# A change to a kernel

A Trainium2 kernel in raw Bass. Each change is traced through the code before it is run; then its result is given, and at the end why.

## The inputs

From the reference program:

~~~python
kernel_name = 'mk_recurrent_d2_jaxref_r8_695a0a'
~~~

The reference program's inputs, by name, type and shape:

~~~text
L0_attn_x: float32 [8, 512, 128]
L0_attn_Wq: float32 [128, 128]
L0_attn_Wk: float32 [128, 128]
L0_attn_Wv: float32 [128, 128]
L0_attn_Wo: float32 [128, 128]
L0_attn_bo: float32 [128]
L0_attn_gamma: float32 [128]
L0_attn_beta: float32 [128]
L0_ffn_router_w: float32 [8, 128]
L0_ffn_w1: float32 [8, 512, 128]
L0_ffn_b1: float32 [8, 512]
L0_ffn_w2: float32 [8, 128, 512]
L0_ffn_b2: float32 [8, 128]
L1_attn_Wqkv: float32 [384, 128]
L1_attn_bqkv: float32 [384]
L1_attn_Wd: float32 [128, 128]
L1_attn_bd: float32 [128]
L1_ffn_w_g: float32 [128, 8]
L1_ffn_c_fc: float32 [8, 128, 512]
L1_ffn_c_proj: float32 [8, 512, 128]
~~~

## The kernel

This version passes the check below. Parts that the changes do not touch are left out, as marked.

~~~python
from contextlib import ExitStack
from itertools import count
import concourse.bass as bass
import numpy as np
from concourse import mybir
P = 128
B, L, D = 8, 512, 128
T = B * L
NT = T // P
LT = L // P
E, H = 8, 512
HC = H // P
NH = 16
# ... lines 14 to 22 stand in the diff
ROWS = len(K_PARTS) * HD
EPS = 1e-5
BIG = -2.0 ** 100
F32 = mybir.dt.float32
BF16 = mybir.dt.bfloat16
# ... lines 28 to 30 left out
AX_X = mybir.AxisListType.X
STAGES = count()
class Chain:
    def __init__(self, eng, sem):
        self.eng, self.sem, self.n = eng, sem, 0
    def __call__(self, ins):
        self.n += 1
        ins.then_inc(self.sem, 1)
        self.eng.wait_ge(self.sem, self.n)
def tensors(nc, ctx):
    sems, stage = [], next(STAGES)
    def sb(name, shape, dt=F32):
        return ctx.enter_context(nc.sbuf_tensor(name, shape, dt))
    def sem(name):
        sems.append(nc.alloc_semaphore(f"{name}_{stage}"))
        return sems[-1]
# ... lines 47 to 52 left out
def normalise(nc, name, x_dram, x, xn, xnT, ident, bank):
    G = LT
    with ExitStack() as ctx:
        sb, sem = tensors(nc, ctx)
# ... lines 57 to 60 left out
        dve_done, xn_ready = sem(name + "dve_done"), sem(name + "xn_ready")
        turned, copied = sem(name + "turned"), sem(name + "copied")
        var_ready, std_ready = sem(name + "var_ready"), sem(name + "std_ready")
        block = ctx.enter_context(nc.Block())
        @block.sync
        def _(sp):
            if x_dram is not None:
                for g in range(B):
                    sp.dma_start(x[:, g * G:(g + 1) * G, :],
                                 x_dram[g].rearrange("(t p) d -> p t d", p=P)).then_inc(x_in[g], 16)
        @block.vector
        def _(dve):
            link = Chain(dve, dve_done)
            for g in range(B):
                s = slice(g * G, (g + 1) * G)
# ... lines 76 to 83 left out
                nc.vector.tensor_scalar(rstd[:, s], mv[:, s, 1], EPS, None, ALU.add).then_inc(var_ready, 1)
            for g in range(B):
                dve.wait_ge(std_ready, g + 1)
                s = slice(g * G, (g + 1) * G)
                link(nc.vector.reciprocal(rstd[:, s], rstd[:, s]))
                for t in range(g * G, (g + 1) * G):
                    last = nc.vector.tensor_scalar(xn[:, t, :], x[:, t, :], mv[:, t, 0:1], rstd[:, t:t + 1],
                                                   ALU.subtract, ALU.mult)
                last.then_inc(xn_ready, 1)
        @block.tensor
        def _(pe):
            for g in range(B):
                pe.wait_ge(xn_ready, g + 1)
                if g >= 2:
                    pe.wait_ge(copied, g - 1)
                for t in range(G):
                    last = nc.tensor.transpose(bank[g % 2][:, t * P:(t + 1) * P], xn[:, g * G + t, :], ident[:, :])
                last.then_inc(turned, 1)
        @block.scalar
        def _(act):
            for g in range(B):
                act.wait_ge(var_ready, g + 1)
                nc.scalar.activation(rstd[:, g * G:(g + 1) * G], rstd[:, g * G:(g + 1) * G], ACT.Sqrt).then_inc(std_ready, 1)
            for g in range(B):
                act.wait_ge(turned, g + 1)
                nc.scalar.copy(xnT[:, g * L:(g + 1) * L], bank[g % 2][:, :]).then_inc(copied, 1)
def linear_attention(nc, xn, xnT, s, w, ident, bank):
    with ExitStack() as ctx:
        sb, sem = tensors(nc, ctx)
        wk, wqv, wo = sb("wk", [P, D]), sb("wqv", [P, 2, D]), sb("wo", [P, D])
        rows = sb("rows", [P, 3, D])
# ... lines 115 to 127 left out
        out_mm, out_read, dve_done = sem("out_mm"), sem("out_read"), sem("attn_dve_done")
        block = ctx.enter_context(nc.Block())
        ps_k, ps_qv, ps_kT, ps_qT, ps_c, ps_o = bank[0], (bank[1], bank[2]), bank[3], bank[4], bank[5], bank[6]
        @block.sync
        def _(sp):
            for dst, src in ((wk[:, :], w["Wk"]), (wqv[:, 0, :], w["Wq"]), (wqv[:, 1, :], w["Wv"]), (wo[:, :], w["Wo"])):
                sp.dma_start(dst, src).then_inc(w_in, 16)
            for i, n in enumerate(("bo", "gamma", "beta")):
                sp.dma_start(rows[:, i, :], w[n].rearrange("(a d) -> a d", a=1).broadcast_to([P, D])).then_inc(w_in, 16)
# ... lines 137 to 185 left out
        def _(act):
            for b in range(B):
# ... lines 188 to 191 left out
                nc.scalar.activation(ek[:, :], ps_k[:, :], ACT.Exp, bias=neg_kmax[:, 0:1],
                                     accum_out=ksum[:, 0:1]).then_inc(k_exp, 1)
# ... lines 194 to 211 left out
                nc.scalar.copy(eqT[:, :], ps_qT[:, :]).then_inc(q_copied, 1)
# ... lines 213 to 215 left out
        def _(dve):
            link = Chain(dve, dve_done)
            def row(i):
                return rows[:, i:i + 1, :].broadcast_to([P, LT, D])
            def maxima(b):
                dve.wait_ge(k_mm, b + 1)
                nc.vector.tensor_reduce(neg_kmax[:, :], ps_k[:, :], AX_X, ALU.max, negate=True).then_inc(k_max, 1)
# ... lines 223 to 230 left out
            for b in range(B):
# ... lines 232 to 247 left out
                nc.vector.tensor_scalar(cw[:, :], ps_c[:, P:2 * P], rk[:, 0:1], float(D) ** -0.5, ALU.mult,
                                        ALU.mult).then_inc(cw_copied, 1)
# ... lines 250 to 264 left out
            nc.vector.tensor_scalar(rstd[:, :], mv[:, :, 1], EPS, None, ALU.add).then_inc(var_ready, 1)
# ... lines 266 to 275 left out
def gate(nc, name, xnT, wg_dram, capacity, cwT_dram, const, bank):
    with ExitStack() as ctx:
        sb, sem = tensors(nc, ctx)
# ... lines 279 to 290 left out
        before = sb(name + "before", [P, 2, E, NT])
        w_in, logits_mm, oh_ready = sem(name + "w_in"), sem(name + "logits_mm"), sem(name + "oh_ready")
        gap_ready, gap_exp, dve_done = sem(name + "gap_ready"), sem(name + "gap_exp"), sem(name + "dve_done")
        ranks_mm, cw_ready, cw_turned = sem(name + "ranks_mm"), sem(name + "cw_ready"), sem(name + "cw_turned")
        cw_copied, cw_out = sem(name + "cw_copied"), sem(name + "cw_out")
        block = ctx.enter_context(nc.Block())
        iota8, ones, upper, ident = const["iota8"], const["ones"], const["upper"], const["ident"]
        @block.sync
        def _(sp):
            sp.dma_start(wg[:, :], wg_dram).then_inc(w_in, 16)
            sp.wait_ge(cw_copied, 1)
            for h in range(2):
                sp.dma_start(cwT_dram.rearrange("(h e) (t p) -> h (e t) p", h=2, p=P)[h],
                             cwT[:, h, :]).then_inc(cw_out, 16)
            sp.wait_ge(cw_out, 32)
# ... lines 306 to 323 left out
        def _(act):
            act.wait_ge(gap_ready, 1)
            nc.scalar.activation(gap[:, :], gap[:, :], ACT.Exp).then_inc(gap_exp, 1)
        @block.vector
        def _(dve):
# ... lines 329 to 365 left out
            nc.vector.tensor_tensor(cw[:, :, :], cw[:, :, :], cw2[:, :, :], ALU.add).then_inc(cw_ready, 1)
            dve.wait_ge(cw_turned, 1)
            nc.vector.tensor_copy(cwT[:, :, :].rearrange("p h q -> p (h q)"), bank[3][:, 0:2 * P]).then_inc(cw_copied, 1)
def experts(nc, name, xnT, acc, w1_dram, w2_dram, b1_dram, b2_dram, cwT_dram, bank):
    NC = T // L
    with ExitStack() as ctx:
        sb, sem = tensors(nc, ctx)
# ... lines 373 to 379 left out
        term = sb(name + "term", [P, 2, L])
        w_in = [sem(f"{name}w_in{i}") for i in range(2)]
        b2_in, up_mm, gelu_done = sem(name + "b2_in"), sem(name + "up_mm"), sem(name + "gelu_done")
        down_mm, term_done, acc_done = sem(name + "down_mm"), sem(name + "term_done"), sem(name + "acc_done")
        bias_mm, acc_set = sem(name + "bias_mm"), sem(name + "acc_set")
        block = ctx.enter_context(nc.Block())
# ... lines 386 to 389 left out
        def _(sp):
            def load(pair, i):
# ... lines 392 to 396 left out
                sp.dma_start(cwb[i][:, :], cwT_dram[bass.ds(e, 1), :].broadcast_to([P, T])).then_inc(w_in[i], 16)
# ... lines 398 to 402 left out
            with sp.Fori(1, E // 2) as pair:
                for i in range(2):
                    sp.wait_ge(down_mm, (pair * 2 + i - 1) * NC)
                    sp.wait_ge(term_done, (pair * 2 + i - 1) * NC)
                    load(pair, i)
        @block.tensor
        def _(pe):
            def up(pair, i, c, first):
                k = (pair * 2 + i) * NC + c
                if c == 0:
                    landed(pe, i, pair)
                for hc in range(HC):
                    if not first:
                        pe.wait_ge(gelu_done, k * HC + (hc + 1 - HC))
                    nc.tensor.matmul(bank[hc][:, :], w1[i][:, hc * P:(hc + 1) * P], xnT[:, c * L:(c + 1) * L],
                                     start=True, stop=True).then_inc(up_mm, 1)
            def down(pair, i, c, first):
                k = (pair * 2 + i) * NC + c
                pe.wait_ge(gelu_done, k * HC + HC)
                if not first:
                    pe.wait_ge(term_done, k - 1)
                for hc in range(HC):
                    last = nc.tensor.matmul(bank[4 + c % 2][:, :], w2[i][:, hc, :], h[c % 2][:, hc, :],
                                            start=(hc == 0), stop=(hc == HC - 1))
                last.then_inc(down_mm, 1)
            def step(pair, i, c, peeled):
# ... lines 429 to 449 left out
            down(E // 2 - 1, 1, NC - 1, False)
        @block.scalar
        def _(act):
            def step(pair, i, c, first):
                k = (pair * 2 + i) * NC + c
                if c == 0 and b1_dram is not None:
                    landed(act, i, pair)
                if not first:
# ... lines 458 to 462 left out
            for i in range(2):
                for c in range(NC):
                    step(0, i, c, i == 0 and c < 2)
            with act.Fori(1, E // 2) as pair:
                for i in range(2):
                    for c in range(NC):
                        step(pair, i, c, False)
        @block.vector
        def _(dve):
            def weigh(pair, i, c, first):
                k = (pair * 2 + i) * NC + c
                if c == 0:
                    landed(dve, i, pair)
                if not first:
                    dve.wait_ge(acc_done, k - 1)
                dve.wait_ge(down_mm, k + 1)
                nc.vector.tensor_tensor(term[:, c % 2, :], bank[4 + c % 2][:, :], cwb[i][:, c * L:(c + 1) * L],
                                        ALU.mult).then_inc(term_done, 1)
            def add(pair, i, c):
                k = (pair * 2 + i) * NC + c
                dve.wait_ge(term_done, k + 1)
                nc.vector.tensor_tensor(acc[:, c * L:(c + 1) * L], acc[:, c * L:(c + 1) * L], term[:, c % 2, :],
                                        ALU.add).then_inc(acc_done, 1)
            def step(pair, i, c, peeled):
                weigh(pair, i, c, peeled and i == 0 and c < 2)
                if c:
                    add(pair, i, c - 1)
                elif i:
                    add(pair, 0, NC - 1)
                elif not peeled:
                    add(pair - 1, 1, NC - 1)
            if b2_dram is None:
                nc.vector.memset(acc[:, :], 0.0).then_inc(acc_set, NC)
            for c in range(NC if b2_dram is not None else 0):
                dve.wait_ge(bias_mm, c + 1)
                nc.vector.tensor_copy(acc[:, c * L:(c + 1) * L], bank[6 + c % 2][:, :]).then_inc(acc_set, 1)
            dve.wait_ge(acc_set, NC)
            for i in range(2):
                for c in range(NC):
                    step(0, i, c, True)
            with dve.Fori(1, E // 2) as pair:
                for i in range(2):
                    for c in range(NC):
                        step(pair, i, c, False)
            add(E // 2 - 1, 1, NC - 1)
class ExpertSteps:
    NC = T // L
    def __init__(self, nc, sb, sem, xnT, acc, w1_dram, w2_dram, cwT_dram, hidden, up_banks, down_bank):
# ... lines 511 to 516 left out
        self.term = sb("step_term", [P, 2, L])
# ... lines 518 to 520 left out
        self.term_done, self.acc_done = sem("step_term"), sem("step_acc")
    def load_expert(self, sp, e):
        if e >= 2:
            sp.wait_ge(self.down_mm, (e - 1) * self.NC)
        sp.dma_start(self.w1[e % 2][:, :], self.w1_dram[e]).then_inc(self.w_in[e % 2], 16)
        sp.dma_start(self.w2[e % 2][:, :, :], self.w2_dram[e].rearrange("(c p) d -> p c d", p=P)).then_inc(self.w_in[e % 2], 16)
    def load_weights(self, sp, k):
        e, c = divmod(k, self.NC)
        if k >= 2:
            sp.wait_ge(self.term_done, k - 1)
        sp.dma_start(self.cwb[k % 2][:, :], self.cwT_dram[e:e + 1, c * L:(c + 1) * L].broadcast_to([P, L])).then_inc(self.cw_in[k % 2], 16)
    def up(self, pe, k):
        e, c = divmod(k, self.NC)
        pe.wait_ge(self.w_in[e % 2], 32 * (e // 2 + 1))
        for hc in range(HC):
            if k >= 1:
                pe.wait_ge(self.gelu_done, (k - 1) * HC + hc + 1)
            self.nc.tensor.matmul(self.up_banks[hc][:, :], self.w1[e % 2][:, hc * P:(hc + 1) * P],
                                  self.xnT[:, c * L:(c + 1) * L], start=True, stop=True).then_inc(self.up_mm, 1)
    def down(self, pe, k):
        e = k // self.NC
        pe.wait_ge(self.gelu_done, (k + 1) * HC)
        if k >= 1:
            pe.wait_ge(self.term_done, k)
        for hc in range(HC):
            last = self.nc.tensor.matmul(self.down_bank[:, :], self.w2[e % 2][:, hc, :], self.h[k % 2][:, hc, :],
                                         start=(hc == 0), stop=(hc == HC - 1))
        last.then_inc(self.down_mm, 1)
    def gelu(self, act, k):
        if k >= 2:
            act.wait_ge(self.down_mm, k - 1)
        for hc in range(HC):
            act.wait_ge(self.up_mm, k * HC + hc + 1)
            self.nc.scalar.activation(self.h[k % 2][:, hc, :], self.up_banks[hc][:, :], ACT.Gelu).then_inc(self.gelu_done, 1)
    def weigh(self, dve, k):
        c = k % self.NC
        dve.wait_ge(self.cw_in[k % 2], 16 * (k // 2 + 1))
        if k >= self.NC + 2:
            dve.wait_ge(self.acc_done, k - self.NC - 1)
# ... lines 560 to 574 stand in the diff
        g = sb(name + "g", [P, 2, LT, P])
        turned, silu_done, prod_done, done = sem(name + "turned"), sem(name + "silu"), sem(name + "prod"), sem(name + "done")
        stored = sem(name + "stored")
        block = ctx.enter_context(nc.Block())
        @block.tensor
        def _(pe):
            for b in range(B):
                if b >= 2:
                    pe.wait_ge(silu_done, b - 1)
                for t in range(LT):
                    last = nc.tensor.transpose(bank[b % 2][:, t * P:(t + 1) * P],
                                               acc[:, (b * LT + t) * P:(b * LT + t + 1) * P], ident[:, :])
                last.then_inc(turned, 1)
        @block.scalar
        def _(act):
            for b in range(B):
                act.wait_ge(turned, b + 1)
                if b >= 2:
                    act.wait_ge(done, b - 1)
                nc.scalar.activation(g[:, b % 2, :, :].rearrange("p t d -> p (t d)"), bank[b % 2][:, :],
                                     ACT.Silu).then_inc(silu_done, 1)
        @block.vector
        def _(dve):
            for b in range(B):
                ts = slice(b * LT, (b + 1) * LT)
                dve.wait_ge(silu_done, b + 1)
                nc.vector.tensor_tensor(g[:, b % 2, :, :], g[:, b % 2, :, :], s[:, ts, :], ALU.mult).then_inc(prod_done, 1)
                dve.wait_ge(prod_done, b + 1)
                nc.vector.tensor_tensor(out[:, ts, :], g[:, b % 2, :, :], x[:, ts, :], ALU.add).then_inc(done, 1)
        @block.sync
        def _(sp):
            if out_dram is not None:
                for b in range(B):
                    sp.wait_ge(done, b + 1)
                    sp.dma_start(out_dram[b].rearrange("(t p) d -> p t d", p=P),
                                 out[:, b * LT:(b + 1) * LT, :]).then_inc(stored, 16)
                sp.wait_ge(stored, 16 * B)
def project_qkv(nc, xnT, w, k_stack, q_stack, vT_dram, v_heads):
    bank = w["bank"]
    with ExitStack() as ctx:
        sb, sem = tensors(nc, ctx)
# ... lines 616 to 618 left out
        part = sb("rot_part", [P, 2, L])
# ... lines 620 to 627 left out
        block = ctx.enter_context(nc.Block())
        PER_ROW = 16 * 4 * len(K_PARTS)
        @block.sync
        def _(sp):
# ... lines 632 to 635 left out
            for b in range(B):
                sp.wait_ge(v_done, b + 1)
                sp.dma_start(vT_dram[:, b * L:(b + 1) * L], v[:, b % 2, :]).then_inc(v_out[b % 2], 16)
                for i, (stack, parts) in enumerate(((q_stack, Q_PARTS), (k_stack, K_PARTS))):
                    sp.wait_ge(split_done, 2 * b + i + 1)
                    for term, p in enumerate(parts):
                        for hh in range(2):
                            sp.dma_start(stack[b, hh, term * HD:(term + 1) * HD].rearrange("d s t -> (d s) t"),
# ... lines 644 to 646 left out
            for b in range(B):
                sp.dma_start(v_heads[b * NH:(b + 1) * NH, :, :],
                             vT_dram.rearrange("(h d) (b t) -> b h d t", h=NH, b=B)[b]).then_inc(v_in, 16)
# ... lines 650 to 653 left out
        def _(pe):
            pe.wait_ge(w_in, 64)
            for b in range(B):
                rhs = xnT[:, b * L:(b + 1) * L]
                if b >= 1:
                    pe.wait_ge(rotated, 2 * b)
                    pe.wait_ge(v_done, b)
                for i in range(5):
                    lhsT = wT[:, i * D:(i + 1) * D] if i < 3 else wsT[:, (i - 3) * D:(i - 2) * D]
                    nc.tensor.matmul(bank[i][:, :], lhsT, rhs, start=True, stop=True).then_inc(mm, 1)
        @block.scalar
        def _(act):
            act.wait_ge(w_in, 64)
            for b in range(B):
# ... lines 668 to 673 left out
                for i in range(2):
                    act.wait_ge(rotated, 2 * b + i + 1)
                    nc.scalar.copy(split[:, i, b % 2, 0, :], qk[:, i, b % 2, :]).then_inc(hi_done, 1)
                for i in range(2):
                    act.wait_ge(rest_done, 2 * b + i + 1)
                    nc.scalar.copy(split[:, i, b % 2, 1, :], rest[:, i, b % 2, :]).then_inc(mid_done, 1)
        @block.vector
        def _(dve):
            dve.wait_ge(w_in, 64)
            for b in range(B):
                dve.wait_ge(mm, 5 * b + 5)
                for i in range(2):
                    d = qk[:, i, b % 2, :]
                    nc.vector.scalar_tensor_tensor(out=d, in0=bank[i][:, :], scalar=bias[:, i:i + 1], in1=rot[:, 0, :],
                                                   op0=ALU.add, op1=ALU.mult)
                    if b or i:
                        dve.wait_ge(rotated, 2 * b + i)
                    nc.vector.scalar_tensor_tensor(out=part[:, i, :], in0=bank[3 + i][:, :], scalar=bias[:, 3 + i:4 + i],
                                                   in1=rot[:, 1, :], op0=ALU.add, op1=ALU.mult).then_inc(part_done, 1)
                    dve.wait_ge(part_done, 2 * b + i + 1)
                    nc.vector.tensor_tensor(d, d, part[:, i, :], ALU.add).then_inc(rotated, 1)
# ... lines 695 to 699 left out
                    dve.wait_ge(mid_done, 2 * b + i + 1)
                    nc.vector.tensor_tensor(split[:, i, b % 2, 2, :], rest[:, i, b % 2, :], split[:, i, b % 2, 1, :],
                                            ALU.subtract).then_inc(split_done, 1)
def solve_attention(nc, A, xnT, acc, w, k_stack, q_stack, max_dram, sum_dram, a_dram):
    bank, big, ident = w["bank"], w["big"], w["ident"]
# ... lines 705 to 716 stand in the diff
        Eoff = shared[:, 0:4 * 3 * 2 * P].rearrange("p (n j h q) -> p n j h q", n=4, j=3, h=2)
        RT = shared[:, 4 * 3 * 2 * P:].rearrange("p (b u q) -> p b u q", b=2, u=LT)
        hidden = [shared[:, i * HC * L:(i + 1) * HC * L].rearrange("p (c t) -> p c t", c=HC) for i in range(2)]
# ... lines 720 to 727 stand in the diff
        masks = sb("masks", [P, 2, P], BF16)
        identb = sb("identb", [P, P], BF16)
        one = sb("one", [P, 32])
        c_in, set_done = sem("solve_c_in"), sem("set_done")
        steps = ExpertSteps(nc, sb, sem, xnT, acc, w["L1_ffn_c_fc"], w["L1_ffn_c_proj"], w["cwT_dram"], hidden,
                            bank[3:7], bank[7])
        with nc.Block() as block:
            @block.sync
            def _(sp):
                sp.dma_start(Rb[:, 0:2, :], w["masks"]).then_inc(c_in, 16)
                for i in range(2):
                    steps.load_expert(sp, i)
                    steps.load_weights(sp, i)
            @block.vector
            def _(dve):
                nc.vector.tensor_copy(identb[:, :], ident[:, :])
                for i in range(2):
                    nc.vector.memset(Qexp[i][:, :, :], 0.0)
                dve.wait_ge(c_in, 16)
# ... lines 747 to 753 stand in the diff
                nc.gpsimd.memset(one[:, HD:HD + 1], 1.0).then_inc(set_done, 1)
                pool.wait_ge(set_done, 1)
        for I in range(-1, LT):
# ... lines 757 to 764 stand in the diff
            def _(sp):
                sp.dma_start(a_dram, A[:, :, :]).then_inc(a_out, 16)
                sp.wait_ge(a_out, 16)
def attend(nc, I, Kst, Qmax, Qexp, k_stack, q_stack, max_dram, sum_dram, mx, mxp, mxT, masks, identb, Ed, Eoff, Apos, one, RT, Rb,
           bank, big):
    now, ahead = I >= 0, I + 1 < LT
    scale = float(HD) ** -0.5
    n_loads = 2 * (1 + 2 * now + ahead)
    keys_now, keys_ahead = (I + 1) * P, (I + 2) * P
    keys = keys_ahead if ahead else keys_now
    with ExitStack() as ctx:
        sb, sem = tensors(nc, ctx)
# ... lines 777 to 783 stand in the diff
        def _(pool):
            for i in range(2):
                if i:
                    pool.wait_ge(ones_set, 2)
                for hh in range(2):
                    nc.gpsimd.memset(Kst[i][64 * hh + 32:64 * hh + 64, :, :], 1.0).then_inc(ones_set, 1)
        @block.sync
        def _(sp):
# ... lines 792 to 794 left out
            def regroup(b):
                sp.wait_ge(sum_out[b % 2], 16 * (b // 2 + 1))
                for u in range(LT):
                    sp.dma_start(Rb[b * NH + 4 * u:b * NH + 4 * u + 4, :, :],
                                 sum_dram[b][:, u, :].rearrange("(g r) q -> g r q", g=4)[:, 0:HD + 1, :]).then_inc(sum_in, 16)
            for b in range(B):
# ... lines 801 to 808 stand in the diff
                    if ahead:
                        sp.wait_ge(max_mm, NH * (b - 1))
                for hh in range(2):
                    r = slice(64 * hh, 64 * hh + ROWS)
                    sp.dma_start(Kst[i][r, :, 0:keys], k_stack[b, hh, :, :, 0:keys]).then_inc(loaded[i], 16)
                    if ahead:
                        sp.dma_start(Qmax[i][r, hh::2, :], q_stack[b, hh, :, :, keys_now:keys_ahead]).then_inc(loaded[i], 16)
                    if now:
                        sp.dma_start(Qexp[i][r, hh::2, :], q_stack[b, hh, :, :, I * P:keys_now]).then_inc(loaded[i], 16)
# ... lines 818 to 823 left out
            if now:
# ... lines 825 to 827 left out
                sp.wait_ge(sum_in, 64 * B)
            if ahead:
                sp.wait_ge(max_copied, 1)
                for b in range(B):
                    for hh in range(2):
                        sp.dma_start(max_dram[b, hh], mxT[b * NH + hh * NSLOT:b * NH + (hh + 1) * NSLOT, :, :]).then_inc(max_out, 16)
                sp.wait_ge(max_out, 16 * 2 * B)
        @block.tensor
        def _(pe):
            def exp_logits(b, s):
                n = b * NSLOT + s
                if n >= 2:
                    pe.wait_ge(exp_done, n - 1)
                for J in range(I + 1):
                    out = big[n % 2][:, J * 2 * P:(J + 1) * 2 * P]
                    last = nc.tensor.matmul(out, Kst[b % 2][:, s, J * P:(J + 1) * P], Qexp[b % 2][:, 2 * s:2 * s + 2, :],
                                            start=True, stop=(J < I), skip_group_check=True)
                last = nc.tensor.matmul(out, identb[:, :], masks[:, 1:2, :].broadcast_to([P, 2, P]), start=False,
                                        stop=True, skip_group_check=True)
                last.then_inc(exp_mm, 1)
            def max_logits(b, s):
                for j in range(2):
                    m = (b * NSLOT + s) * 2 + j
                    if m >= 2:
                        pe.wait_ge(max_done, m - 1)
                    nc.tensor.matmul(bank[4 + m % 2][:, 0:keys_ahead], Qmax[b % 2][:, 2 * s + j, :],
# ... lines 854 to 856 left out
            def sums(b, u):
                n = b * NSLOT + 2 * u
# ... lines 859 to 861 left out
                for J in range(I, -1, -1):
                    for g in range(4):
                        bh = b * NH + 4 * u + g
                        row = (J * BH + bh) * (HD + 1)
                        last = nc.tensor.matmul(bank[6 + b % 2][32 * g:32 * g + 32, u * P:(u + 1) * P],
                                                one[:, :] if J == I else Apos[:, row:row + 32],
                                                Ed[:, bh, :] if J == I else Eoff[:, (n + g // 2) % 4, J, g % 2, :],
                                                start=(J == I), stop=(J == 0), skip_group_check=True)
                last.then_inc(sum_mm, 1)
            for b in range(B):
                pe.wait_ge(loaded[b % 2], 16 * n_loads * (b // 2 + 1))
                for s in range(NSLOT):
# ... lines 874 to 881 left out
            if ahead:
                pe.wait_ge(parts_done, 5)
                pe.wait_ge(max_done, BH)
# ... lines 885 to 888 left out
        def _(act):
            for n in range(B * NSLOT if now else 0):
                b, s = divmod(n, NSLOT)
                act.wait_ge(exp_mm, n + 1)
                if I:
                    if n >= 4:
                        act.wait_ge(sum_mm, n // 2 - 1)
                    nc.scalar.activation(Eoff[:, n % 4, 0:I, :, :].rearrange("p j h q -> p (j h q)"),
                                         big[n % 2][:, 0:I * 2 * P], ACT.Exp, scale=scale)
                nc.scalar.activation(Ed[:, 2 * n:2 * n + 2, :].rearrange("p h q -> p (h q)"),
# ... lines 899 to 905 stand in the diff
                        m = b * NH + h
                        dve.wait_ge(max_mm, m + 1)
                        c = b * NH + (h % 2) * NSLOT + h // 2
                        nc.vector.tensor_reduce(mx[:, 0, c:c + 1], bank[4 + m % 2][:, 0:keys_ahead], AX_X, ALU.max,
                                                negate=True).then_inc(max_done, 1)
# ... lines 911 to 916 left out
            if ahead:
                link = Chain(dve, parts_done)
                dve.wait_ge(max_done, BH)
                link(nc.vector.tensor_copy(mxp[:, 0, :], mx[:, 0, :]))
                link(nc.vector.tensor_tensor(mx[:, 1, :], mx[:, 0, :], mxp[:, 0, :], ALU.subtract))
                link(nc.vector.tensor_copy(mxp[:, 1, :], mx[:, 1, :]))
                link(nc.vector.tensor_tensor(mx[:, 0, :], mx[:, 1, :], mxp[:, 1, :], ALU.subtract))
                link(nc.vector.tensor_copy(mxp[:, 2, :], mx[:, 0, :]))
# ... lines 925 to 1042 stand in the diff
        sb, sem = tensors(nc, ctx)
        wdT, bd, aT = sb("wdT", [P, D]), sb("bd", [P, D]), sb("aT", [P, T])
        x_in = sem("x_in")
        w_in, a_in, mm, read = sem("wd_in"), [sem(f"a_in{b}") for b in range(B)], sem("wd_mm"), sem("wd_read")
        block = ctx.enter_context(nc.Block())
        @block.sync
        def _(sp):
            sp.dma_start(wdT[:, :], w["wdT"]).then_inc(w_in, 16)
            sp.dma_start(bd[:, :], w["bd"].rearrange("(a d) -> a d", a=1).broadcast_to([P, D])).then_inc(w_in, 16)
            for b in range(B):
                sp.dma_start(aT[:, b * L:(b + 1) * L],
                             a_dram.rearrange("(b h) d t -> b (h d) t", b=B)[b]).then_inc(a_in[b], 16)
            sp.dma_start(x[:, :, :].rearrange("p (b t) d -> p b t d", b=B),
                         x_dram.rearrange("b (t p) d -> p b t d", p=P)).then_inc(x_in, 16)
            sp.wait_ge(x_in, 16)
        @block.tensor
        def _(pe):
            pe.wait_ge(w_in, 32)
            for b in range(B):
                pe.wait_ge(a_in[b], 16)
                if b >= 2:
                    pe.wait_ge(read, b - 1)
                for t in range(LT):
                    last = nc.tensor.matmul(bank[b % 2][:, t * P:(t + 1) * P], aT[:, (b * LT + t) * P:(b * LT + t + 1) * P],
                                            wdT[:, :], start=True, stop=True)
                last.then_inc(mm, 1)
        @block.vector
        def _(dve):
            dve.wait_ge(w_in, 32)
            for b in range(B):
                dve.wait_ge(mm, b + 1)
                nc.vector.tensor_tensor(s[:, b * LT:(b + 1) * LT, :], bank[b % 2][:, :].rearrange("p (t d) -> p t d", t=LT),
                                        bd[:, :].rearrange("p (a d) -> p a d", a=1).broadcast_to([P, LT, D]),
                                        ALU.add).then_inc(read, 1)
def program(nc, w, cst, out, dbg=None):
    with ExitStack() as ctx:
        sb, sem = tensors(nc, ctx)
        big = [ctx.enter_context(nc.psum_tensor(f"banks{i}", [P, 1024], F32)) for i in range(4)]
        bank = [big[i // 2][:, (i % 2) * 512:(i % 2 + 1) * 512] for i in range(8)]
        cwT_dram = nc.dram_tensor("cwT_dram", (E, T), F32).ap()
        const = {n: sb(n + "_c", list(cst[n].shape)) for n in ("ident", "upper", "ones", "iota8")}
# ... lines 1084 to 1086 left out
            def _(sp):
                for n, t in const.items():
                    sp.dma_start(t[:, :], cst[n]).then_inc(c_in, 16)
                sp.wait_ge(c_in, 16 * len(const))
        ident = const["ident"]
# ... lines 1092 to 1094 left out
        a_dram = nc.dram_tensor("a_dram", (BH, HD, L), F32).ap()
        k_stack = nc.dram_tensor("k_stack", (B, 2, ROWS, NSLOT, L), BF16).ap()
        q_stack = nc.dram_tensor("q_stack", (B, 2, ROWS, NSLOT, L), BF16).ap()
        max_dram = nc.dram_tensor("max_dram", (B, 2, NSLOT, 3, P), BF16).ap()
        sum_dram = nc.dram_tensor("sum_dram", (B, P, LT, P), F32).ap()
        more = {**w, **cst, "bank": bank, "big": big, "ident": ident, "cwT_dram": cwT_dram}
        with ExitStack() as layer:
            sb, _ = tensors(nc, layer)
            x, xn, s = sb("x", [P, NT, D]), sb("xn", [P, NT, D]), sb("s", [P, NT, D])
            normalise(nc, "n0_", w["L0_attn_x"], x, xn, xnT, ident, bank)
            linear_attention(nc, xn, xnT, s, {n: w["L0_attn_" + n] for n in ("Wq", "Wk", "Wv", "Wo", "bo", "gamma", "beta")},
                             ident, bank)
# ... lines 1107 to 1109 left out
            combine(nc, "c0_", x, s, acc, x, x_dram, ident, bank)
            normalise(nc, "n1_", None, x, xn, xnT, ident, bank)
        gate(nc, "g1_", xnT, w["L1_ffn_w_g"], CAP, cwT_dram, const, bank)
        acc = ctx.enter_context(nc.sbuf_tensor("acc1", [P, T], F32))
        with ExitStack() as layer:
            sb, _ = tensors(nc, layer)
            A = sb("A", [P, HD, L])
            project_qkv(nc, xnT, more, k_stack, q_stack, vT_dram, A)
            solve_attention(nc, A, xnT, acc, more, k_stack, q_stack, max_dram, sum_dram, a_dram)
        with ExitStack() as layer:
# ... lines 1120 to 1122 left out
            combine(nc, "c1_", x, s, acc, x, out, ident, bank)
def _layouts(a):
# ... lines 1125 to 1129 left out
    w["L0_b1T"] = a["L0_ffn_b1"].reshape(E, HC, P).transpose(0, 2, 1)
    for n in ("L1_ffn_w_g", "L1_ffn_c_fc", "L1_ffn_c_proj"):
        w[n] = a[n]
    order = np.arange(D).reshape(NSLOT, 2, HD).transpose(1, 2, 0)
    swap = order[:, [1, 0, *range(2, HD)]].ravel()
# ... lines 1135 to 1143 left out
def _constants():
    i = np.arange(P)
    t = np.arange(L, dtype=np.float32)
    rot = np.zeros((2, HD, NSLOT, 2, L), np.float32)
# ... lines 1148 to 1177 left out
~~~

## The check

Each version is built for the chip and then run in the instruction-level simulator with its race detector on. The run must end, and the outputs must be finite and agree with the reference within bounds. A version can fail by a data race, a semaphore race, a deadlock, NaN or inf, wrong values, a read of memory that it has not written, or a refusal by the build. The simulator fills memory that was never written with NaN and refuses most reads of bytes that still belong to an earlier tile.

## Change 1, to the kernel above

~~~diff
--- before.py
+++ after.py
@@ -14,9 +14,12 @@
 HD = D // NH
 BH = B * NH
 CAP = 1280
-SB = 64
-NSUB = P // SB
-STEP_US = 7.0
+GROUP = 4
+OWN = 8
+PRODS = 4
+RING = 32
+STEP_US = 9.0
+AHEAD_US = 10.0
 NSLOT = NH // 2
 K_PARTS = (0, 1, 2, 0, 1, 0)
 Q_PARTS = (0, 0, 0, 1, 1, 2)
@@ -560,15 +563,15 @@
         dve.wait_ge(self.down_mm, k + 1)
         out = self.acc[:, c * L:(c + 1) * L] if k < self.NC else self.term[:, k % 2, :]
         self.nc.vector.tensor_tensor(out, self.down_bank[:, :], self.cwb[k % 2][:, :], ALU.mult).then_inc(self.term_done, 1)
-    def add(self, dve, k):
+    def add(self, pool, k):
         if k < self.NC:
             return
         c = k % self.NC
-        dve.wait_ge(self.term_done, k + 1)
-        if k >= 2 * self.NC:
-            dve.wait_ge(self.acc_done, k - 2 * self.NC + 1)
+        pool.wait_ge(self.term_done, k + 1)
+        if k > self.NC:
+            pool.wait_ge(self.acc_done, k - self.NC)
         out = self.acc[:, c * L:(c + 1) * L]
-        self.nc.vector.tensor_tensor(out, out, self.term[:, k % 2, :], ALU.add).then_inc(self.acc_done, 1)
+        self.nc.gpsimd.tensor_tensor(out, out, self.term[:, k % 2, :], ALU.add).then_inc(self.acc_done, 1)
 def combine(nc, name, x, s, acc, out, out_dram, ident, bank):
     with ExitStack() as ctx:
         sb, sem = tensors(nc, ctx)
@@ -705,12 +708,11 @@
     with ExitStack() as ctx:
         sb, sem = tensors(nc, ctx)
         probs = sb("Kst_Pn", [P, NSLOT * L])
+        assert RING * P == NSLOT * L
         Kst = [probs[:, i * NSLOT * L // 2:(i + 1) * NSLOT * L // 2].bitcast(BF16).rearrange("p (s t) -> p s t", s=NSLOT)
                for i in range(2)]
-        Pn = probs[:, 0:SB * SB].rearrange("p (i j) -> p i j", i=SB)
-        second = sb("Qmax1_upd", [P, NH * P // 2])
-        Qmax = [sb("Qmax0", [P, NH, P], BF16), second[:, :].bitcast(BF16).rearrange("p (h q) -> p h q", h=NH)]
-        upd = second[0:SB, 0:BH * HD].rearrange("p (b d) -> p b d", d=HD)
+        Pn = probs[:, :].rearrange("p (i j) -> p i j", i=RING)
+        Qmax = [sb(f"Qmax{i}", [P, NH, P], BF16) for i in range(2)]
         Qexp = [sb(f"Qexp{i}", [P, NH, P], BF16) for i in range(2)]
         Ed = sb("Ed", [P, BH, P])
         shared = sb("Eoff_RT_hidden", [P, 4 * 2 * L])
@@ -720,8 +722,7 @@
         Apos = sb("Apos", [P, (LT * BH) * (HD + 1) + 32])
         Rb = sb("Rb", [P, HD + 1, P])
         rZ = sb("rZ", [P, P])
-        pd = sb("pd", [P, SB])
-        prod = sb("prod", [P, HD, SB])
+        prod = sb("prod", [P, PRODS, P])
         mx = sb("mx", [P, 2, BH])
         mxp = sb("mxp", [P, 3, BH], BF16)
         mxT = sb("mxT", [P, 3, P], BF16)
@@ -747,7 +748,8 @@
                 nc.vector.tensor_copy(masks[:, :, :], Rb[:, 0:2, :])
             @block.gpsimd
             def _(pool):
-                nc.gpsimd.memset(Qmax[0][:, :, :], 0.0)
+                for i in range(2):
+                    nc.gpsimd.memset(Qmax[i][:, :, :], 0.0)
                 nc.gpsimd.memset(Apos[:, :], 1.0)
                 nc.gpsimd.memset(one[:, 0:HD], 0.0)
                 nc.gpsimd.memset(one[:, HD + 1:32], 0.0)
@@ -757,8 +759,7 @@
             attend(nc, I, Kst, Qmax, Qexp, k_stack, q_stack, max_dram, sum_dram, mx, mxp, mxT, masks, identb, Ed, Eoff, Apos,
                    one, RT, Rb, bank, big)
             if I >= 0:
-                for s in range(NSUB):
-                    solve_block(nc, I, s, Ed, upd, Rb, rZ, Pn, pd, prod, A, Apos, ident, bank, steps)
+                solve_block(nc, I, Ed, Rb, rZ, Pn, prod, A, Apos, ident, bank, steps)
         a_out = sem("a_out")
         with nc.Block() as block:
             @block.sync
@@ -777,7 +778,7 @@
         loaded = [sem(f"stacks_in{i}") for i in range(2)]
         max_mm, max_done, exp_mm, exp_done = sem("max_mm"), sem("max_done"), sem("exp_mm"), sem("exp_done")
         sum_mm, sum_read, sum_out = sem("sum_mm"), sem("sum_read"), [sem(f"sum_out{i}") for i in range(2)]
-        sum_in, ones_set, zeros_set = sem("sum_in"), sem("ones_set"), sem("zeros_set")
+        sum_in, ones_set = sem("sum_in"), sem("ones_set")
         parts_done, max_turned, max_copied, max_out = sem("parts"), sem("max_turned"), sem("max_copied"), sem("max_out")
         block = ctx.enter_context(nc.Block())
         @block.gpsimd
@@ -801,8 +802,6 @@
                 i = b % 2
                 if b < 2:
                     sp.wait_ge(ones_set, 2 + 2 * b)
-                if b == 1:
-                    sp.wait_ge(zeros_set, 1)
                 if b >= 2:
                     if now:
                         sp.wait_ge(exp_mm, NSLOT * (b - 1))
@@ -899,7 +898,6 @@
                                      big[n % 2][:, I * 2 * P:(I + 1) * 2 * P], ACT.Exp, scale=scale).then_inc(exp_done, 1)
         @block.vector
         def _(dve):
-            nc.vector.memset(Qmax[1][:, :, :], 0.0).then_inc(zeros_set, 1)
             for b in range(B):
                 if ahead:
                     for h in range(NH):
@@ -925,118 +923,120 @@
                 dve.wait_ge(max_turned, 1)
                 nc.vector.tensor_copy(mxT[:, :, :].rearrange("p a q -> p (a q)"),
                                       bank[4][:, :].bitcast(BF16)[:, 0:3 * P]).then_inc(max_copied, 1)
-def solve_block(nc, I, s, Ed, upd, Rb, rZ, Pn, pd, prod, A, Apos, ident, bank, steps):
+def row_us(r):
+    return 0.55 + 0.0083 * (r + 1)
+def solve_block(nc, I, Ed, Rb, rZ, Pn, prod, A, Apos, ident, bank, steps):
+    per = steps.NC * E // LT
+    k0 = I * per
+    turned_by = [next((r for r in range(0, P, GROUP) if sum(map(row_us, range(r))) > STEP_US * k + AHEAD_US), P)
+                 for k in range(per)] + [P]
+    turned_by = [range(a // GROUP, b // GROUP) for a, b in zip([0] + turned_by, turned_by)]
     with ExitStack() as ctx:
         sb, sem = tensors(nc, ctx)
-        upd_mm, upd_copied, upd_turned = sem("upd_mm"), sem("upd_copied"), sem("upd_turned")
-        probs_turned, probs_read, dve_done = sem("probs_turned"), sem("probs_read"), sem("solve_dve")
-        rz_done, solved, rows_turned, rows_copied = sem("rz_done"), sem("solved"), sem("rows_turned"), sem("rows_copied")
+        rz_done, rb_done = sem("rz_done"), sem("rb_done")
+        probs_turned, probs_in = sem("probs_turned"), sem("probs_in")
+        own_done, row_done, rows_turned, rows_copied = sem("own_done"), sem("row_done"), sem("rows_turned"), sem("rows_copied")
         block = ctx.enter_context(nc.Block())
-        r0, t0 = s * SB, I * P + s * SB
-        per = steps.NC * E // (LT * NSUB)
-        k0 = (I * NSUB + s) * per
-        first_down = k0 - (s > 0)
-        downs = range(first_down, k0 + per - (s < NSUB - 1))
-        PER = 512 // SB
-        NG = SB // PER
+        t0 = I * P
         solved_rows = Apos[:, I * BH * (HD + 1):(I + 1) * BH * (HD + 1)].rearrange("p (b d) -> p b d", d=HD + 1)
         @block.sync
         def _(sp):
-            if s == 0 and I:
+            if I:
                 for i in range(2):
                     steps.load_expert(sp, 2 * I + i)
             for k in range(max(k0, 2), k0 + per):
                 steps.load_weights(sp, k)
         @block.tensor
         def _(pe):
-            steps.up(pe, k0)
-            if s:
-                for bh in range(BH):
-                    row = (I * BH + bh) * (HD + 1)
-                    last = nc.tensor.matmul(bank[bh // 64][0:SB, (bh % 64) * HD:(bh % 64 + 1) * HD],
-                                            Ed[0:r0, bh, r0:r0 + SB], Apos[0:r0, row:row + HD], start=True, stop=True)
-                last.then_inc(upd_mm, 1)
-                pe.wait_ge(upd_copied, 1)
-                for d in range(HD):
-                    last = nc.tensor.transpose(bank[2][:, d * SB:(d + 1) * SB], upd[:, :, d], ident[0:SB, 0:SB])
-                last.then_inc(upd_turned, 1)
-            for n in range(NG):
-                if n >= 2:
-                    pe.wait_ge(probs_read, n - 1)
-                for i in range(PER):
-                    last = nc.tensor.transpose(bank[n % 2][:, i * SB:(i + 1) * SB],
-                                               Ed[r0:r0 + SB, :, r0 + n * PER + i], ident[r0:r0 + SB, r0:r0 + SB])
+            def turn(g):
+                if g >= 2:
+                    pe.wait_ge(probs_in, (g - 1) * GROUP)
+                keys = -(-(g + 1) * GROUP // 32) * 32
+                for i in range(GROUP):
+                    last = nc.tensor.transpose(bank[g % 2][:, i * P:i * P + keys], Ed[0:keys, :, g * GROUP + i],
+                                               ident[0:keys, 0:keys])
                 last.then_inc(probs_turned, 1)
-            for k in range(k0, k0 + per):
-                if k > k0:
-                    steps.up(pe, k)
-                if k - 1 in downs:
-                    steps.down(pe, k - 1)
-            if s == NSUB - 1:
-                steps.down(pe, k0 + per - 1)
-            pe.wait_ge(solved, 1)
+            for k in range(per):
+                for g in turned_by[k]:
+                    turn(g)
+                steps.up(pe, k0 + k)
+                if k:
+                    steps.down(pe, k0 + k - 1)
+            for g in turned_by[per]:
+                turn(g)
+            steps.down(pe, k0 + per - 1)
+            pe.wait_ge(probs_in, P)
             for d in range(HD):
-                last = nc.tensor.transpose(bank[d // 4][0:r0 + SB, (d % 4) * P:(d % 4 + 1) * P],
-                                           A[:, d, I * P:t0 + SB], ident[:, :])
-            last.then_inc(rows_turned, 1)
+                pe.wait_ge(row_done, HD * (P - 2) + d + 1)
+                last = nc.tensor.transpose(bank[d // 4][:, (d % 4) * P:(d % 4 + 1) * P], A[:, d, t0:t0 + P], ident[:, :])
+                if d % 4 == 3:
+                    last.then_inc(rows_turned, 1)
         @block.scalar
         def _(act):
-            steps.gelu(act, k0)
-            if s:
-                act.wait_ge(upd_mm, 1)
-                for i in range(2):
-                    last = nc.scalar.copy(upd[:, 64 * i:64 * i + 64, :], bank[i][0:SB, :].rearrange("p (b d) -> p b d", d=HD))
-                last.then_inc(upd_copied, 1)
-            for k in range(k0 + 1, k0 + per):
-                steps.gelu(act, k)
-            act.wait_ge(rows_turned, 1)
+            def copy(g):
+                act.wait_ge(probs_turned, g + 1)
+                if (g + 1) * GROUP > RING:
+                    act.wait_ge(row_done, HD * ((g + 1) * GROUP - RING - 1))
+                for i in range(GROUP):
+                    r = g * GROUP + i
+                    nc.scalar.activation(Pn[:, r % RING, 0:r + 1], bank[g % 2][:, i * P:i * P + r + 1], ACT.Copy,
+                                         scale=rZ[:, r:r + 1]).then_inc(probs_in, 1)
+            act.wait_ge(rz_done, 1)
+            for k in range(per):
+                for g in turned_by[k]:
+                    copy(g)
+                steps.gelu(act, k0 + k)
+            for g in turned_by[per]:
+                copy(g)
             for i in range(2):
-                last = nc.scalar.copy(solved_rows[0:r0 + SB, :, 4 * i:4 * i + 4].rearrange("p b d -> p d b"),
-                                      bank[i][0:r0 + SB, :].rearrange("p (d b) -> p d b", d=4))
-            last.then_inc(rows_copied, 1)
+                act.wait_ge(rows_turned, i + 1)
+                nc.scalar.copy(solved_rows[:, :, 4 * i:4 * i + 4].rearrange("p b d -> p d b"),
+                               bank[i][:, :].rearrange("p (d b) -> p d b", d=4)).then_inc(rows_copied, 1)
+        @block.gpsimd
+        def _(pool):
+            for k in range(k0, k0 + per):
+                steps.add(pool, k)
         @block.vector
         def _(dve):
-            link = Chain(dve, dve_done)
-            rows = A[:, :, t0:t0 + SB]
-            if s == 0:
-                link(nc.vector.reciprocal(rZ[:, :], Rb[:, HD, :]))
-                link(nc.vector.tensor_tensor(Rb[:, 0:HD, :], Rb[:, 0:HD, :],
-                                             rZ[:, :].rearrange("p (a q) -> p a q", a=1).broadcast_to([P, HD, P]), ALU.mult))
-            else:
-                dve.wait_ge(upd_turned, 1)
-                link(nc.vector.tensor_tensor(prod[:, :, :], bank[2][:, 0:HD * SB].rearrange("p (d q) -> p d q", d=HD),
-                                             rZ[:, r0:r0 + SB].rearrange("p (a q) -> p a q", a=1).broadcast_to([P, HD, SB]), ALU.mult))
-                link(nc.vector.tensor_tensor(Rb[:, 0:HD, r0:r0 + SB], Rb[:, 0:HD, r0:r0 + SB], prod[:, :, :], ALU.add))
-            for n in range(NG):
-                dve.wait_ge(probs_turned, n + 1)
-                z = rZ[:, r0 + n * PER:r0 + (n + 1) * PER].rearrange("p (i a) -> p i a", a=1).broadcast_to([P, PER, SB])
-                nc.vector.tensor_tensor(Pn[:, n * PER:(n + 1) * PER, :],
-                                        bank[n % 2][:, :].rearrange("p (i j) -> p i j", i=PER), z,
-                                        ALU.mult).then_inc(probs_read, 1)
-            dve.wait_ge(probs_read, NG)
-            diag = Pn.rearrange("p i j -> p (i j)")[:, ::SB + 1]
-            link(nc.vector.tensor_copy(pd[:, :], diag))
-            link(nc.vector.tensor_tensor(rows, rows, pd[:, :].rearrange("p (a q) -> p a q", a=1).broadcast_to([P, HD, SB]), ALU.mult))
-            nc.vector.memset(diag, 1.0)
-            link(nc.vector.tensor_tensor(rows, rows, Rb[:, 0:HD, r0:r0 + SB], ALU.add))
+            def own_terms(g, part):
+                ts = slice(t0 + g * OWN, t0 + (g + 1) * OWN)
+                first = g * OWN % RING
+                diag = Pn.rearrange("p i j -> p (i j)")[:, first * P + g * OWN:(first + OWN - 1) * P + (g + 1) * OWN:P + 1]
+                if part == 0:
+                    dve.wait_ge(probs_in, (g + 1) * OWN)
+                    nc.vector.tensor_tensor(A[:, :, ts], A[:, :, ts], diag.rearrange("p (a i) -> p a i", a=1).broadcast_to([P, HD, OWN]),
+                                            ALU.mult).then_inc(own_done, 1)
+                else:
+                    dve.wait_ge(own_done, 3 * g + 1)
+                    nc.vector.memset(diag, 1.0).then_inc(own_done, 1)
+                    nc.vector.tensor_tensor(A[:, :, ts], A[:, :, ts], Rb[:, 0:HD, g * OWN:(g + 1) * OWN],
+                                            ALU.add).then_inc(own_done, 1)
+            nc.vector.reciprocal(rZ[:, :], Rb[:, HD, :]).then_inc(rz_done, 1)
+            dve.wait_ge(rz_done, 1)
+            nc.vector.tensor_tensor(Rb[:, 0:HD, :], Rb[:, 0:HD, :], rZ[:, :].rearrange("p (a q) -> p a q", a=1).broadcast_to([P, HD, P]),
+                                    ALU.mult).then_inc(rb_done, 1)
+            dve.wait_ge(rb_done, 1)
+            own_terms(0, 0)
+            own_terms(0, 1)
             step, us = 0, 0.0
-            for r in range(1, SB):
-                n = r + 1
-                link(nc.vector.tensor_tensor(prod[:, :, 0:n], A[:, :, t0:t0 + n],
-                                             Pn[:, r:r + 1, 0:n].broadcast_to([P, HD, n]), ALU.mult))
-                last = nc.vector.tensor_reduce(A[:, :, t0 + r], prod[:, :, 0:n], AX_X, ALU.add)
-                if r < SB - 1:
-                    link(last)
-                else:
-                    last.then_inc(solved, 1)
-                us += 0.35 + 0.017 * r
-                if step < len(downs) and us > STEP_US * (step + 1):
-                    steps.weigh(dve, downs[step])
-                    steps.add(dve, downs[step])
-                    step, us = step + 1, us + 1.2
-            for k in downs[step:]:
-                steps.weigh(dve, k)
-                steps.add(dve, k)
+            for r in range(1, P):
+                g = r // OWN + 1
+                if r % OWN in (OWN - 4, OWN - 2) and g < P // OWN:
+                    own_terms(g, (r % OWN) // (OWN - 2))
+                if r % OWN == 0 or r == 1:
+                    dve.wait_ge(own_done, 3 * (r // OWN + 1))
+                for d in range(HD):
+                    if r > 1 or d >= PRODS:
+                        dve.wait_ge(row_done, HD * (r - 1) + d + 1 - PRODS)
+                    nc.vector.scalar_tensor_tensor(out=prod[:, d % PRODS, 0:r + 1], in0=A[:, d, t0:t0 + r + 1], scalar=1.0,
+                                                   in1=Pn[:, r % RING, 0:r + 1], op0=ALU.mult, op1=ALU.mult,
+                                                   accum_out=A[:, d, t0 + r:t0 + r + 1]).then_inc(row_done, 1)
+                us += row_us(r)
+                if step < per and us > STEP_US * (step + 1) + STEP_US:
+                    steps.weigh(dve, k0 + step)
+                    step += 1
+            for k in range(step, per):
+                steps.weigh(dve, k0 + k)
 def project_out(nc, x, x_dram, s, w, a_dram):
     bank = w["bank"]
     with ExitStack() as ctx:
~~~

### Trace

1. Hunks in order.
- Constants: SB, NSUB and STEP_US=7 go. GROUP=4, OWN=8, PRODS=4, RING=32, STEP_US=9 and AHEAD_US=10 come in.
- `add` moves from Vector to GpSimd, with new `acc_done` waits.
- Buffers: `Pn` becomes 32 rows of 128 over `probs`; `Qmax[1]` becomes its own tile; `upd` and `pd` go; `prod` becomes [P, 4, 128].
- Set-up: GpSimd zeroes both `Qmax` tiles. `zeros_set`, its wait and the per-call memset go from `attend`.
- `solve_block` is rewritten for one 128-row block: `turned_by`, `turn`, `copy`, `own_terms`, a fused row step, and expert steps interleaved on all engines. It uses banks 0-1 here and banks 3-7 for the experts.

2. Space. `Qmax1_upd` was 16·128/2·4 = 4096 bytes and `Qmax1` is 16·128·2 = 4096. `prod` was 8·64·4 = 2048 and is 4·128·4 = 2048. `pd` frees 256. `RING * P == NSLOT * L` is 32·128 = 8·512 = 4096, so the assert holds. Nothing grows.

3. `Qmax[1]` zeros. The set-up Block now writes them, and loads rewrite only `Qmax[i][r, hh::2, :]`. Since `upd` no longer shares the bytes, the zeros survive, and the removed wait guarded only the removed memset.

4. GpSimd `add`. Operands are `acc` and `term`, both SBUF; no PSUM is touched, which the Trainium skill's GPSIMD page forbids. Slot `term[k % 2]`: weigh k waits `acc_done >= k-9`, and add k-2 is number k-2-8+1 = k-9. For `acc`, add k (number k-7) waits `acc_done >= k-8`, so every earlier add is complete. For k=8, `term_done >= 9` covers weigh 0's write of the same chunk. Ordered.

5. Row step. Counts on `row_done`: row r, d is number 8(r-1)+d+1. `prod[:, d % 4]` was last written four instructions earlier, and the wait is `8(r-1)+d+1-4`, exactly that one. Row r reads A[:, d, t0+r-1], finished at 8(r-2)+d+1 = 8(r-1)+d-7, below the wait. Last row, r=127, d=7: wait 1012, while the writer in row 126 is number 1008. Ordered.

6. `own_terms`. For g=1: part 0 at r=4 waits `probs_in >= 16`; part 1 at r=6 waits `own_done >= 4`; row 8 waits 6. The diagonal slice starts at first·128+8g, step 129, with 8 elements. The multiply, memset and add are ordered by these waits.

7. `Pn` ring. `copy(8)` writes rows 32-35 into slots 0-3 and waits `row_done >= 8·(36-33) = 24`, which is row 3 complete. Transitively, `own_done` 3 was already awaited at row 1. Bank reuse: `turn(g)` waits `probs_in >= (g-1)*4`, the end of copy g-2. Both hold.

8. Progress. Could Vector demand probabilities that TensorE turns only after a weigh that Vector has not yet issued? TensorE's order is `turned_by[k]`, `up(k0+k)`, `down(k0+k-1)`. The call `down` waits `term_done >= k`, so `down(k0+k-1)` needs local weighs 0..k-2. With local weighs 0..j-1 issued, TensorE completes `down(j)` in iteration j+1, then turns `turned_by[j+2]`, does `up(j+2)`, and stops at `down(j+1)`, which needs weigh j. Thus the reachable rows end at the bound for k=j+2: the first multiple of 4, R, with S(R) > 9(j+2)+10.

9. S(n) = sum of `row_us` over range(n) = 0.55n + 0.00415·n(n+1). Vector's `us` before row r omits row 0, so it is S(r) - 0.558. Weigh `step` is issued when `us > 9(step+1)+9`. At r = 8g-4, part 0 needs rows through r+11, so R must reach r+12.
- r=4: j=0, bound 28. S(12)=7.2, below the bound, so R ≥ 16. Enough.
- r=60: us=47.6, weighs fire at 18, 27, 36 and 45, so j=4; bound 64. S(68)=56.9. Enough.
- r=92: us=85.5, j=8, bound 100. S(100)=96.9. Enough.
- r=100: us=96.36, j=9, bound 109. S(108)=108.25. Just enough.
- r=108: S(108)=59.4+48.854=108.254, us=107.696. Step 10 fires only above 9·11+9=108, so j=10. The bound is 9·12+10=118. S(112)=114.12 and S(116)=120.12, so R=116, yet 120 is needed.

10. Following r=108. 108 % 8 = 4 and g = 14, which is below 16, so `own_terms(14, 0)` runs before row 108 and executes `dve.wait_ge(probs_in, (g + 1) * OWN)`, that is 120. Groups 0..28 (rows 0..115) lie in `turned_by[0..12]`; group 29 (rows 116..119) lies in `turned_by[13]`. TensorE at k=12 turns to row 115, issues `up(k0+12)`, then `down(k0+11)`, which waits `term_done >= k0+11`. Vector has issued local weighs 0..9, so `term_done` is k0+10. The missing increment is weigh local 10, which sits after row 107's check (not met, 107.696 < 108) and after the blocked wait in Vector's program.

11. Could anything else release it? `probs_in` is raised only in `copy`, once per row, after `probs_turned`. Group 29's turn follows `down(k0+11)` in TensorE program order, so `probs_in` stops at 116. `term_done` is raised only by `weigh`, on Vector. No other engine increments either. The cycle is closed: Vector waits on ScalarE's copy, that on TensorE's turn, that on Vector's weigh. It uses only compile-time numbers, so it occurs on every schedule, first at I=0 where k0=0.

12. Remaining places. The final transposes wait `probs_in >= 128` and `row_done >= 1008+d+1`, the last row's count; banks 0-1 are free by then. The `accum_out` operand writes SBUF; its reduction semantics are not printed, and the Trainium skill does not say how this op's accumulator combines. No earlier ordering fault was found.

13. Weighing: the accesses traced are ordered, while the schedule arithmetic at row 108 leaves the ring four rows short of what `own_terms(14, 0)` demands. That stall is certain. The forecast is a deadlock in the first solved block.

Verdict before the run: it deadlocks (chance of passing: 4 in 100).

### Result

The version deadlocked.

~~~text
DeadlockException: Deadlock detected!
simulate(): machine quiescent with 46 timeline(s) still parked — deadlock:
  core 0 I-6267: parked on SemWait { wait: SyncWait { sync_type: semaphore, id: 110, ant_name: Some("step_term_11"), wait_mode: sem_ge_imm, wait_value: Some(11), wait_reg: None }, receive_overhead_ns: 0 }
  core 0 I-6599: parked on SemWait { wait: SyncWait { sync_type: semaphore, id: 110, ant_name: Some("step_term_11"), wait_mode: sem_ge_imm, wait_value: Some(11), wait_reg: None }, receive_overhead_ns: 29 }
  core 0 I-6971: parked on SemWait { wait: SyncWait { sync_type: semaphore, id: 114, ant_name: Some("probs_turned_14"), wait_mode: sem_ge_imm, wait_value: Some(30), wait_reg: None }, receive_overhead_ns: 4 }
  core 0 I-7027: parked on SemWait { wait: SyncWait { sync_type: semaphore, id: 110, ant_name: Some("step_term_11"), wait_mode: sem_ge_imm, wait_value: Some(11), wait_reg: None }, receive_overhead_ns: 8 }
  core 0 I-8873: parked on SemWait 
~~~

## Trying a fix

Steps 8 to 11 found it: `step_term_11 >= 11` is the wait of `down(11)`, of `add(10)` and of `load_weights(12)`, while `probs_turned_14 >= 30` is ScalarE's `copy(29)`. The message is cut inside Vector's line, before its semaphore and value. The turns need a larger `AHEAD_US`.

~~~diff
--- before.py
+++ after.py
@@ -20,5 +20,5 @@
 RING = 32
 STEP_US = 9.0
-AHEAD_US = 10.0
+AHEAD_US = 14.0
 NSLOT = NH // 2
 K_PARTS = (0, 1, 2, 0, 1, 0)
~~~

Before row r, TensorE's bound is at least S(r) - 0.558 + 14, and `own_terms` needs S(r+8) within it. The worst gap, at r=116, is 12.40 + 0.558 = 12.96, so every wait is reached. Turning earlier adds roughly 11 rows of lead at most when a weigh waits, well inside `RING`'s 32, so no reverse stall follows. No space changes. What remains is a value or race fault beyond row 108, chiefly `accum_out`. Chance of passing: 80 in 100.

The patched version passed the check.

The pass confirms that an `AHEAD_US` of 14 closes the stall in every block. The patched version was not run on a chip. It cures the fault: no wait is added or dropped, and only the place of turns and copies among the expert steps moves. It gives up no part of the change, though the margin still rests on `row_us`. Issuing `weigh` at a lower threshold than `STEP_US * (step + 1) + STEP_US` is another place to mend, which was not run.

## Why change 1 failed

Deciding rule, from the code: queues run in program order, so rows that Vector awaits must be turned before TensorE can block on a weigh that Vector has not issued. The old `solve_block` kept to it: Vector's row loop held no wait for a turn, since all probabilities were turned and read before its first `weigh`.

The waits are compile-time numbers, so a chip would hang too (not run); the Trainium skill's page on debugging hangs lists unsatisfiable semaphore waits as a cause.

The trace in hindsight. The forecast was right, and by the real cause. Steps 8 to 11 decided it, and they hold. Step 9 sampled rows 4, 60, 92, 100 and 108; rows 52, 68, 76 and 84 recount as sufficient too, with bounds 55, 73, 82 and 91. Step 12's open doubt about how `accum_out` combines is settled for the simulator only: the patched version keeps that line and passes. The run showed no second fault.

To carry over. When a rewrite places instructions on several in-order queues from separate estimated-time thresholds, compute both placements at each coupling wait, late rows included, and check that what one queue awaits is issued before the other can block on it.
